# A change to a kernel

A Trainium2 kernel in raw Bass. Each change is traced through the code before it is run; then its result is given, and at the end why.

## The inputs

The reference program's inputs, by name, type and shape:

~~~text
L0_attn_hidden_states: float32 [8, 512, 128]
L0_attn_in_proj_w: float32 [512, 128]
L0_attn_conv_w: float32 [256, 1, 4]
L0_attn_conv_bias: float32 [256]
L0_attn_x_proj_w: float32 [40, 256]
L0_attn_dt_proj_w: float32 [256, 8]
L0_attn_dt_proj_bias: float32 [256]
L0_attn_A_log: float32 [256, 16]
L0_attn_D_skip: float32 [256]
L0_attn_convb_w: float32 [256, 1, 4]
L0_attn_convb_bias: float32 [256]
L0_attn_x_proj_b_w: float32 [40, 256]
L0_attn_dt_proj_b_w: float32 [256, 8]
L0_attn_dt_proj_b_bias: float32 [256]
L0_attn_A_b_log: float32 [256, 16]
L0_attn_D_b_skip: float32 [256]
L0_attn_out_proj_w: float32 [128, 256]
L0_ffn_weight: float32 [128, 128]
~~~

## The kernel

This version passes the check below. Parts that the changes do not touch are left out, as marked.

~~~python
from contextlib import ExitStack
import numpy as np
import concourse.bass as bass
from concourse import mybir
F32 = mybir.dt.float32
ALU = mybir.AluOpType
ACT = mybir.ActivationFunctionType
AX = mybir.AxisListType
P = 128
NB, L, DM = 8, 512, 128
DI, NS, DR, TAPS = 256, 16, 8, 4
NH = DI // P
CB = 32
NJ = P // CB
NR = P // CB
NQ = NS // NR
SLOTS = NH * NQ
PER_B = 2 * SLOTS
NC = L // P
PAD = TAPS - 1
LN_EPS, Q_FLOOR, Q_POS, Q_NEG = 1e-5, 1e-5, 7.0, 8.0
ROUND = 12582912.0
DMA = 16
XC = 64
RING = 4
ACT_R = (0, 1, 2)
POOL_R = 3
NX = NQ - 1
SKIP_AT = 3
def build(nc, x, win_t, wz_t, conv_w, cols, xproj_t, dt_t, a_log, wout_t, ffn_w, had, ident_d, sum_sel_d, spread_d, out):
    ctx = ExitStack()
    with ctx:
        def sb(name, shape):
            return ctx.enter_context(nc.sbuf_tensor(name, shape, F32))
        def ps(name, shape):
            return ctx.enter_context(nc.psum_tensor(name, shape, F32))
        def sem(name):
            return ctx.enter_context(nc.semaphore(name))
# ... lines 39 to 50 left out
        ident = sb("ident", [P, P])
# ... lines 52 to 73 left out
        xdbl = [sb(f"xdbl{d}", [P, L]) for d in range(2)]
# ... lines 75 to 79 left out
        b_t = [sb(f"b_t{d}", [P, NC, NS]) for d in range(2)]
# ... lines 81 to 88 left out
        pb = ps("pb", [P, 2, L])
        d_scr = [nc.dram_tensor(f"d_scr{d}", [NH, P, L], F32, kind="Internal").ap() for d in range(2)]
        bc_scr = [nc.dram_tensor(f"bc_scr{d}", [2 * NS, L], F32, kind="Internal").ap() for d in range(2)]
# ... lines 92 to 108 left out
        xnt_ready = sem("xnt_ready")
# ... lines 110 to 115 left out
        xq_ready = sem("xq_ready")
        xqt_filled = sem("xqt_filled")
        xqt_ready = sem("xqt_ready")
        z_filled = sem("z_filled")
        z_tanh = sem("z_tanh")
        gate_ready = sem("gate_ready")
# ... lines 122 to 124 left out
        u_ready = sem("u_ready")
        xdbl_filled = sem("xdbl_filled")
        xdbl_ready = sem("xdbl_ready")
        bt_filled = sem("bt_filled")
        bt_ready = sem("bt_ready")
# ... lines 130 to 138 left out
        delta_ready = sem("delta_ready")
# ... lines 140 to 142 left out
        dut_ready = sem("dut_ready")
# ... lines 144 to 154 left out
        sum_done = sem("sum_done")
        y_read = sem("y_read")
        out_filled = sem("out_filled")
        out_ready = sem("out_ready")
        out_stored = sem("out_stored")
        block = ctx.enter_context(nc.Block())
        def wait(eng, s, count):
            if not isinstance(count, int) or count > 0:
                eng.wait_ge(s, count)
        def batches(eng, body):
# ... lines 165 to 167 left out
            body(NB - 1)
        def first(b):
            return isinstance(b, int) and b == 0
        def last(b):
            return isinstance(b, int) and b == NB - 1
        @block.sync
        def _(sp):
            def rows(ap, b):
                return ap[bass.ds(b, 1)].rearrange("b (c p) d -> p (b c) d", p=P)
            def load_x(b):
                src = rows(x, b)
                wait(sp, xn_ready, b)
                sp.dma_start(x_ln[:, :, :], src).then_inc(x_loaded, DMA)
# ... lines 181 to 184 left out
            def store_out(b):
                dst = rows(out, b)
                wait(sp, out_ready, b + 1)
                sp.dma_start(dst, x_res[:, :, :]).then_inc(out_stored, DMA)
            def store_bc(d, V):
                sp.wait_ge(xdbl_ready, V + 1)
                sp.dma_start(bc_scr[d], xdbl[d][DR:DR + 2 * NS, :]).then_inc(bc_stored, DMA)
            def load_bc(d, V):
                sp.wait_ge(bc_stored, DMA * (V + 1))
                for r in range(NR):
                    sp.dma_start(b_rep[d][CB * r:CB * (r + 1), :],
                                 bc_scr[d][r:r + 1, :].broadcast_to([CB, L])).then_inc(b_loaded[d], DMA)
                by_r = bc_scr[d][NS:2 * NS, :].rearrange("(q r) l -> r q l", r=NR)
                for r in range(NR):
                    sp.dma_start(c_rep[d][CB * r:CB * (r + 1), :, :],
                                 by_r[r:r + 1].broadcast_to([CB, NQ, L])).then_inc(c_loaded[d], DMA)
            def load_delta(d, h):
                by_j = d_scr[d][h].rearrange("(j p) l -> p j l", p=CB)
                for r in range(NR):
                    sp.dma_start(rep[d][h][CB * r:CB * (r + 1), :, :], by_j).then_inc(rep_loaded[d][h], DMA)
            def spread(d, V):
                store_bc(d, V)
                sp.wait_ge(delta_ready, V + 1)
                sp.dma_start(d_scr[d].rearrange("h p l -> p h l"), t_pos[:, :, :]).then_inc(delta_stored, DMA)
                load_bc(d, V)
# ... lines 210 to 213 left out
            for d in range(2):
                sp.dma_start(conv_wt[d][:, :, :], conv_w[d:d + 1].broadcast_to([P, TAPS, DI])).then_inc(conv_loaded, DMA)
            sp.dma_start(wz[:, :], wz_t).then_inc(w_loaded, DMA)
            sp.dma_start(col[:, :, :, :], cols).then_inc(w_loaded, DMA)
# ... lines 218 to 223 left out
            for d in range(2):
                sp.dma_start(xproj[d][:, :, 0:DR + 2 * NS], xproj_t[d]).then_inc(w_loaded, DMA)
                sp.dma_start(dtw[d][0:DR, :], dt_t[d]).then_inc(w_loaded, DMA)
            store_bc(0, 0)
            load_bc(0, 0)
# ... lines 229 to 231 left out
            load_delta(0, 0)
            sp.wait_ge(delta_ready, 1)
            sp.dma_start(d_scr[0][1], t_pos[:, 1, :]).then_inc(delta_stored, DMA)
            sp.wait_ge(delta_stored, DMA)
            load_delta(0, 1)
            def body(b):
                if not last(b):
                    load_x(b + 1)
                spread(1, 2 * b + 1)
                if not last(b):
                    spread(0, 2 * b + 2)
                if not first(b):
                    store_out(b - 1)
                load_res(b)
# ... lines 246 to 248 left out
        W_LOADS = 7 + 4
        WIN = hst[0][:, 0, 0:DI]
# ... lines 251 to 253 left out
        def _(act):
            act.dma_start(WIN, win_t).then_inc(conv_loaded, DMA)
            act.dma_start(fw, ffn_w).then_inc(conv_loaded, DMA)
            act.dma_start(ident[:, :], ident_d).then_inc(conv_loaded, DMA)
            def log_var(b):
                act.wait_ge(ln_step, 14 * b + 8)
                nc.scalar.activation(rstd[:, :], var[:, :], ACT.Ln).then_inc(rstd_guess, 1)
            def guess_rstd(b):
                act.wait_ge(rstd_guess, 2 * b + 1)
                nc.scalar.activation(rstd[:, :], rstd[:, :], ACT.Exp, scale=-0.5).then_inc(rstd_guess, 1)
            def normalize(b):
                act.wait_ge(ln_step, 14 * b + 14)
                for c in range(NC):
                    ins = nc.scalar.activation(xn[:, c, :], x_ln[:, c, :], ACT.Identity, bias=shift[:, c:c + 1], scale=rstd[:, c:c + 1])
                ins.then_inc(xn_ready, 1)
            def keep_xnt(b):
                act.wait_ge(xnt_filled, b + 1)
                wait(act, conv_filled, 4 * b)
                wait(act, z_filled, 2 * b)
                wait(act, kept_ready, b)
                nc.scalar.activation(xnt[:, PAD:PAD + L], pb[:, 0, :], ACT.Copy).then_inc(xnt_ready, 1)
            def keep_longer(b):
                act.wait_ge(xnt_ready, b + 1)
                wait(act, had_filled, b)
                nc.scalar.activation(xnt_kept[:, :], xnt[:, PAD:PAD + L], ACT.Copy).then_inc(kept_ready, 1)
            def keep_xqt(b):
                act.wait_ge(xqt_filled, b + 1)
                nc.scalar.activation(xqt[:, :], pb[:, 0, :], ACT.Copy).then_inc(xqt_ready, 1)
            def u_sigmoid(d, V, h):
                act.wait_ge(conv_filled, 2 * V + h + 1)
                wait(act, delta_ready, V)
                nc.scalar.activation(t_exp[:, h, :], pb[:, 1 - h, :], ACT.Tanh, bias=half_bias[:, d, h:h + 1], scale=0.5).then_inc(u_step, 1)
                act.wait_ge(u_step, 2 * V + h + 1)
                nc.scalar.activation(t_exp[:, h, :], t_exp[:, h, :], ACT.Copy, bias=0.5, scale=0.5).then_inc(u_sig, 1)
            def keep_xdbl(d, V):
                act.wait_ge(xdbl_filled, V + 1)
                wait(act, dt_filled, 2 * V - 2)
                wait(act, bc_stored, DMA * V - DMA)
                nc.scalar.activation(xdbl[d][0:XC, :], pb[0:XC, 1, :], ACT.Copy).then_inc(xdbl_ready, 1)
            def keep_bt(d, V):
                act.wait_ge(bt_filled, V + 1)
                wait(act, bm_pool, NX * (V - 1))
                nc.scalar.activation(b_t[d][:, :, :], pb[:, 0, 0:NC * NS].rearrange("p (c n) -> p c n", c=NC), ACT.Copy).then_inc(bt_ready, 1)
            def softplus_in(d, V):
                wait(act, u_ready, 2 * V + 2)
                wait(act, delta_stored, DMA * V)
                wait(act, du_ready, V)
                for n, h in enumerate((1, 0)):
                    act.wait_ge(dt_filled, 2 * V + n + 1)
                    nc.scalar.activation(t_exp[:, h, :], pb[:, h, :], ACT.Abs, bias=col[:, d, 1, h:h + 1]).then_inc(sp_step, 1)
                    nc.scalar.activation(t_pos[:, h, :], pb[:, h, :], ACT.Relu, bias=col[:, d, 1, h:h + 1]).then_inc(sp_step, 1)
            def first_softplus():
                act.wait_ge(u_ready, 2)
                act.wait_ge(dt_filled, 1)
                nc.scalar.activation(t_exp[:, 0, :], pb[:, 0, :], ACT.Abs, bias=col[:, 0, 1, 0:1]).then_inc(sp_step, 1)
# ... lines 309 to 311 left out
                act.wait_ge(first_step, 1)
                nc.scalar.activation(pb[:, 0, :], t_exp[:, 0, :], ACT.Copy, bias=1.0).then_inc(first_step, 1)
                act.wait_ge(dt_filled, 2)
                nc.scalar.activation(t_exp[:, 1, :], pb[:, 1, :], ACT.Abs, bias=col[:, 0, 1, 1:2]).then_inc(sp_step, 1)
# ... lines 316 to 318 left out
                act.wait_ge(sp_step, 5)
                nc.scalar.activation(pb[:, 1, :], t_exp[:, 1, :], ACT.Copy, bias=1.0).then_inc(sp_step, 1)
                act.wait_ge(first_step, 2)
                nc.scalar.activation(t_log[:, 0, :], pb[:, 0, :], ACT.Ln).then_inc(first_step, 1)
                act.wait_ge(sp_step, 6)
                nc.scalar.activation(t_log[:, 1, :], pb[:, 1, :], ACT.Ln).then_inc(log_ready, 1)
            def softplus_log(V):
                act.wait_ge(sp_step, 6 * V + 4)
                nc.scalar.activation(t_exp[:, :, :], t_exp[:, :, :], ACT.Exp, scale=-1.0).then_inc(sp_step, 1)
                act.wait_ge(sp_step, 6 * V + 5)
                nc.scalar.activation(pb[:, :, :], t_exp[:, :, :], ACT.Copy, bias=1.0).then_inc(sp_step, 1)
                act.wait_ge(sp_step, 6 * V + 6)
                wait(act, t_filled, NJ * (SLOTS * (V - 1) + NH))
                wait(act, dut_filled, 2 * V)
                nc.scalar.activation(t_log[:, :, :], pb[:, :, :], ACT.Ln).then_inc(log_ready, 1)
            def keep_dut(d, V, n):
                act.wait_ge(dut_filled, 2 * V + n + 1)
                wait(act, bm_pool, NX * (V - 1))
                nc.scalar.activation(du_t[d][:, 2 * n:2 * n + 2, :, :],
                                     pb[:, 1 - n, :].rearrange("p (c j e) -> p c j e", c=2, j=NH * NJ), ACT.Copy).then_inc(dut_ready, 1)
            def z_sigmoid(b):
                wait(act, y_read, 2 * b)
                for h in range(NH):
                    act.wait_ge(z_filled, 2 * b + h + 1)
                    nc.scalar.activation(gate[:, h, :], pb[:, h, :], ACT.Tanh, scale=0.5).then_inc(z_tanh, 1)
            def inputs_t(d, U, q, c):
                if c % 2 == 0:
                    act.wait_ge(dut_ready, 2 * U + c // 2 + 1)
                if c == 0:
                    act.wait_ge(bt_ready, U + 1)
                    wait(act, t_filled, NJ * (SLOTS * U + (4 if q == 3 else -2 if q == 1 else 0)))
                for r in ACT_R:
                    n = NR * q + r
                    ins = nc.scalar.activation(dbx_t[(NX * d + q - 1) % 2][:, c, :, r, :], du_t[d][:, c, :, :], ACT.Copy, scale=b_t[d][:, c, n:n + 1])
                if c == NC - 1:
                    ins.then_inc(bm_act, 1)
            def decays(b, d, s, p):
                S = PER_B * b + SLOTS * d + s
                q, h = divmod(s, NH)
                if p == 0 and q == 0:
                    act.wait_ge(rep_loaded[d][h], DMA * NR * (b + 1))
                wait(act, scan_done, NJ * S + 2 * p - 6)
                for j in (2 * p, 2 * p + 1):
                    nc.scalar.activation(da[s % 2][:, j, 1:L], rep[d][h][:, j, 1:L], ACT.Exp, scale=neg_a[:, d, h, j, q:q + 1]).then_inc(decay_done, 1)
# ... lines 363 to 366 left out
            act.wait_ge(w_loaded, DMA * W_LOADS)
            nc.scalar.activation(neg_a[:, :, :, :, :], neg_a[:, :, :, :, :], ACT.Exp).then_inc(a_exp, 1)
            act.wait_ge(weights_ready, 3)
            u_sigmoid(0, 0, 0)
            u_sigmoid(0, 0, 1)
            keep_xdbl(0, 0)
            first_softplus()
            act.wait_ge(bt_filled, 1)
            nc.scalar.activation(b_t[0][:, :, :], y[:, 1, 0:NC * NS].rearrange("p (c n) -> p c n", c=NC), ACT.Copy).then_inc(bt_ready, 1)
            keep_dut(0, 0, 0)
            keep_dut(0, 0, 1)
            inputs_t(0, 0, 1, 0)
            def unit(b, d):
                U = 2 * b + d
                V, e = U + 1, 1 - d
                nxt = d == 0 or not last(b)
                for s in range(SLOTS):
                    decays(b, d, s, 0)
                    if s == 0:
                        if d == 0 and not first(b):
                            keep_dut(d, U, 1)
                        inputs_t(d, U, 1, 1)
                    if s == 1:
                        inputs_t(d, U, 1, 3)
                        if nxt:
                            u_sigmoid(e, V, 1)
                    if s == 2:
                        if nxt:
                            keep_xdbl(e, V)
                        if d == 0 and not first(b):
                            keep_xqt(b - 1)
                        inputs_t(d, U, 2, 2)
                        if nxt:
                            keep_bt(e, V)
                    if s == 3 and nxt:
                        softplus_log(V)
                        if d == 0 and not last(b):
                            log_var(b + 1)
                    if s in (4, 5):
                        inputs_t(d, U, 3, 2 * (s - 4))
                    if s == 6 and d == 0 and not last(b):
                        normalize(b + 1)
                    if s == 7 and d == 0:
                        if not last(b):
                            keep_xnt(b + 1)
                        keep_dut(e, V, 0)
                    decays(b, d, s, 1)
                    if s == 0:
                        inputs_t(d, U, 1, 2)
                        if nxt:
                            u_sigmoid(e, V, 0)
                    if s == 1:
                        inputs_t(d, U, 2, 0)
                        inputs_t(d, U, 2, 1)
                    if s == 2:
                        inputs_t(d, U, 2, 3)
                        if nxt:
                            softplus_in(e, V)
                    if s == 3 and d == 0 and not last(b):
                        guess_rstd(b + 1)
                    if s in (4, 5):
                        inputs_t(d, U, 3, 2 * (s - 4) + 1)
                    if s == 5 and d == 0:
                        z_sigmoid(b)
                    if s == 6 and d == 0:
                        keep_longer(b)
                    if s == 7 and nxt:
                        keep_dut(e, V, 1 - d)
                        inputs_t(e, V, 1, 0)
            def body(b):
                unit(b, 0)
                unit(b, 1)
            batches(act, body)
            keep_xqt(NB - 1)
        @block.vector
        def _(dve):
            def statistics(b):
                dve.wait_ge(x_loaded, DMA * (b + 1))
                wait(dve, xn_ready, b)
                for c in range(NC):
                    ins = nc.vector.bn_stats(stats[:, c, :], x_ln[:, c, :])
                ins.then_inc(stats_ready, 1)
            def token_max(b):
                dve.wait_ge(had_filled, b + 1)
                wait(dve, xq_ready, b)
                xh = pb[:, 0, :].rearrange("p (c i) -> p c i", c=NC)
                nc.vector.tensor_reduce(amax[:, :], xh, AX.X, ALU.max, apply_absolute_value=True).then_inc(amax_ready, 1)
            def quantize(b):
                dve.wait_ge(q_step, b + 1)
                nc.vector.reciprocal(qinv[:, :], qscale[:, :]).then_inc(qinv_ready, 1)
                dve.wait_ge(qinv_ready, b + 1)
                wait(dve, xqt_filled, b)
                for c in range(NC):
                    at = slice(P * c, P * (c + 1))
                    ins = nc.vector.tensor_scalar(pb[:, 0, at], pb[:, 0, at], qinv[:, c:c + 1], ROUND, ALU.mult, ALU.add)
                ins.then_inc(xq_step, 1)
                dve.wait_ge(xq_step, 2 * b + 1)
                nc.vector.tensor_scalar(pb[:, 0, :], pb[:, 0, :], ROUND, Q_POS, ALU.subtract, ALU.min).then_inc(xq_step, 1)
                dve.wait_ge(xq_step, 2 * b + 2)
                for c in range(NC):
                    ins = nc.vector.tensor_scalar(xq[:, c, :], pb[:, 0, P * c:P * (c + 1)], -Q_NEG, qscale[:, c:c + 1], ALU.max, ALU.mult)
                ins.then_inc(xq_ready, 1)
            def gates(b, h):
                dve.wait_ge(z_tanh, 2 * b + h + 1)
                nc.vector.scalar_tensor_tensor(gate[:, h, :], gate[:, h, :], 1.0, pb[:, h, :], ALU.add, ALU.mult).then_inc(gate_ready, 1)
            def make_u(d, V, h):
                dve.wait_ge(u_sig, 2 * V + h + 1)
                wait(dve, sum_done, SLOTS * (V - 2) + SKIP_AT)
                nc.vector.scalar_tensor_tensor(u[d][:, h, :], pb[:, 1 - h, :], col[:, d, 0, h:h + 1], t_exp[:, h, :], ALU.add, ALU.mult).then_inc(u_ready, 1)
            def log1p(V):
                dve.wait_ge(log_ready, V + 1)
                nc.vector.scalar_tensor_tensor(pb[:, :, :], pb[:, :, :], 1.0, t_log[:, :, :], ALU.subtract, ALU.subtract).then_inc(cor_step, 1)
                dve.wait_ge(cor_step, 2 * V + 1)
                nc.vector.scalar_tensor_tensor(pb[:, :, :], pb[:, :, :], 0.0, t_exp[:, :, :], ALU.max, ALU.subtract).then_inc(cor_step, 1)
            def delta(V):
                dve.wait_ge(cor_step, 2 * V + 2)
                nc.vector.tensor_tensor(t_pos[:, :, :], t_pos[:, :, :], pb[:, :, :], ALU.subtract).then_inc(delta_ready, 1)
            def times_b(b, d, s, p):
                S = PER_B * b + SLOTS * d + s
# ... lines 486 to 490 left out
            def scan(b, d, s, p):
                S = PER_B * b + SLOTS * d + s
                if s < NH:
                    times_b(b, d, s, p)
                    dve.wait_ge(b_scaled, 2 * NH * (2 * b + d) + 2 * s + p + 1)
                if p == 0:
                    wait(dve, sum_done, S - RING + 1)
                for j in (2 * p, 2 * p + 1):
                    dve.wait_ge(t_filled, NJ * S + j + 1)
                    dve.wait_ge(decay_done, NJ * S + j + 1)
                    nc.vector.tensor_tensor_scan(hst[s % RING][:, j, :], da[s % 2][:, j, :], b_ps[:, j, :],
                                                 0.0, ALU.mult, ALU.add).then_inc(scan_done, 1)
            def gate_y(b, h):
                dve.wait_ge(sum_done, PER_B * (b + 1) - NH + h + 1)
                dve.wait_ge(gate_ready, 2 * b + 2)
                nc.vector.tensor_tensor(y_gated[:, h, :], y[:, h, :], gate[:, h, :], ALU.mult).then_inc(y_read, 1)
            def add_residual(b, at):
                dve.wait_ge(out_filled, b + 1)
                dve.wait_ge(xres_loaded, DMA * (b + 1))
                nc.vector.tensor_tensor(x_res[:, :, :], at.rearrange("p (c o) -> p c o", c=NC), x_res[:, :, :], ALU.add).then_inc(out_ready, 1)
            statistics(0)
            for n in range(2):
                nc.vector.memset(da[n][:, :, 0:1], 0.0).then_inc(zeroed, 1)
            dve.wait_ge(conv_loaded, DMA * 5)
            for d in range(2):
                nc.vector.tensor_tensor(conv_wt[d][:, :, :], conv_wt[d][:, :, :], hst[0][:, 0:1, 0:DI].broadcast_to([P, TAPS, DI]), ALU.mult).then_inc(weights_ready, 1)
            dve.wait_ge(w_loaded, DMA * W_LOADS)
            nc.vector.tensor_scalar(half_bias[:, :, :], col[:, :, 0, :], 0.5, None, ALU.mult).then_inc(weights_ready, 1)
            for d in range(2):
                for h in range(NH):
                    nc.vector.tensor_scalar(skip[:, d, h, :], ident[:, :], col[:, d, 2, h:h + 1], None, ALU.mult).then_inc(set_step, 1)
            nc.vector.tensor_scalar(wout[:, :, :], wout[:, :, :], 0.5, None, ALU.mult).then_inc(weights_ready, 1)
            nc.vector.tensor_reduce(fcol[:, 0:1], fw, AX.X, ALU.add, apply_absolute_value=True).then_inc(set_step, 1)
            dve.wait_ge(set_step, 5)
            nc.vector.tensor_scalar(fcol[:, 1:2], fcol[:, 0:1], 1.0 / DM, Q_FLOOR, ALU.mult, ALU.max).then_inc(set_step, 1)
# ... lines 526 to 547 left out
            nc.vector.scalar_tensor_tensor(pb[:, 1, :], pb[:, 1, :], 1.0, t_log[:, 1, :], ALU.subtract, ALU.subtract).then_inc(cor_step, 1)
            dve.wait_ge(cor_step, 1)
            nc.vector.scalar_tensor_tensor(pb[:, 1, :], pb[:, 1, :], 0.0, t_exp[:, 1, :], ALU.max, ALU.subtract).then_inc(cor_step, 1)
            dve.wait_ge(cor_step, 2)
            nc.vector.tensor_tensor(t_pos[:, 1, :], t_pos[:, 1, :], pb[:, 1, :], ALU.subtract).then_inc(delta_ready, 1)
            def unit(b, d):
                U = 2 * b + d
                V, e = U + 1, 1 - d
                nxt = d == 0 or not last(b)
                for s in range(SLOTS):
                    scan(b, d, s, 0)
                    if s == 0 and nxt:
                        make_u(e, V, 0)
                    if s == 1 and d == 0 and not first(b):
                        gate_y(b - 1, 1)
                    if s == 3 and nxt:
                        log1p(V)
                    if s == 5:
                        if d == 0:
                            gates(b, 0)
                            gates(b, 1)
                        else:
                            token_max(b)
                    if s == 6 and d == 1:
                        quantize(b)
                    scan(b, d, s, 1)
                    if s == 0:
                        if nxt:
                            make_u(e, V, 1)
                        if d == 0 and not first(b):
                            gate_y(b - 1, 0)
                    if s == 1 and d == 0 and not last(b):
                        statistics(b + 1)
                    if s == 3 and nxt:
                        delta(V)
                    if s == 5 and d == 1 and not first(b):
                        add_residual(b - 1, pb[:, 1, :])
            def body(b):
                unit(b, 0)
                unit(b, 1)
            batches(dve, body)
            gate_y(NB - 1, 0)
            gate_y(NB - 1, 1)
            add_residual(NB - 1, pb[:, 1, :])
        @block.gpsimd
        def _(pool):
            def states_times_c(b, d, s, p):
                S = PER_B * b + SLOTS * d + s
                q, h = divmod(s, NH)
                pool.wait_ge(scan_done, NJ * S + 2 * p + 2)
                if s == 0 and p == 0:
                    pool.wait_ge(c_loaded[d], DMA * NR * (b + 1))
                two = slice(2 * p, 2 * p + 2)
                nc.gpsimd.tensor_tensor(hst[s % RING][:, two, :], hst[s % RING][:, two, :], c_rep[d][:, q:q + 1, :].broadcast_to([P, 2, L]), ALU.mult).then_inc(prod_done, 1)
            def inputs_free(U, q):
                pool.wait_ge(dut_ready, 2 * U + 2)
                pool.wait_ge(bt_ready, U + 1)
                wait(pool, t_filled, NJ * (SLOTS * U + (4 if q == 3 else -2 if q == 1 else 0)))
            def inputs_t(d, q):
                n = NR * q + POOL_R
                by_c = b_t[d][:, :, n:n + 1].unsqueeze(3).broadcast_to([P, NC, NH * NJ, CB])
                nc.gpsimd.tensor_tensor(dbx_t[(NX * d + q - 1) % 2][:, :, :, POOL_R, :], du_t[d][:, :, :, :], by_c, ALU.mult).then_inc(bm_pool, 1)
            def make_du(d, V):
                pool.wait_ge(delta_ready, V + 1)
                pool.wait_ge(u_ready, 2 * V + 2)
                wait(pool, dut_filled, 2 * V)
                nc.gpsimd.tensor_tensor(du[:, :, :], t_pos[:, :, :], u[d][:, :, :], ALU.mult).then_inc(du_ready, 1)
            def moments(b):
                pool.wait_ge(stats_ready, b + 1)
                nc.gpsimd.tensor_tensor(msum[:, :], stats[:, :, 1], stats[:, :, 4], ALU.add).then_inc(ln_step, 1)
                nc.gpsimd.tensor_tensor(mdiff[:, :], stats[:, :, 1], stats[:, :, 4], ALU.subtract).then_inc(ln_step, 1)
                nc.gpsimd.tensor_tensor(var[:, :], stats[:, :, 2], stats[:, :, 5], ALU.add).then_inc(ln_step, 1)
                pool.wait_ge(ln_step, 14 * b + 3)
                nc.gpsimd.tensor_tensor(mdiff[:, :], mdiff[:, :], mdiff[:, :], ALU.mult).then_inc(ln_step, 1)
                nc.gpsimd.tensor_scalar(var[:, :], var[:, :], 1.0 / DM, LN_EPS, ALU.mult, ALU.add).then_inc(ln_step, 1)
                nc.gpsimd.tensor_scalar(msum[:, :], msum[:, :], -0.5, None, ALU.mult).then_inc(ln_step, 1)
                pool.wait_ge(ln_step, 14 * b + 4)
                nc.gpsimd.tensor_tensor(mdiff[:, :], mdiff[:, :], const[:, 0, :], ALU.mult).then_inc(ln_step, 1)
                pool.wait_ge(ln_step, 14 * b + 7)
                nc.gpsimd.tensor_tensor(var[:, :], var[:, :], mdiff[:, :], ALU.add).then_inc(ln_step, 1)
            def refine(b):
                pool.wait_ge(rstd_guess, 2 * b + 2)
                nc.gpsimd.tensor_tensor(shift[:, :], rstd[:, :], rstd[:, :], ALU.mult).then_inc(ln_step, 1)
                nc.gpsimd.tensor_tensor(var[:, :], var[:, :], const[:, 2, :], ALU.mult).then_inc(ln_step, 1)
                pool.wait_ge(ln_step, 14 * b + 10)
                nc.gpsimd.tensor_tensor(shift[:, :], shift[:, :], var[:, :], ALU.mult).then_inc(ln_step, 1)
                pool.wait_ge(ln_step, 14 * b + 11)
                nc.gpsimd.tensor_tensor(shift[:, :], const[:, 1, :], shift[:, :], ALU.subtract).then_inc(ln_step, 1)
                pool.wait_ge(ln_step, 14 * b + 12)
                nc.gpsimd.tensor_tensor(rstd[:, :], rstd[:, :], shift[:, :], ALU.mult).then_inc(ln_step, 1)
                pool.wait_ge(ln_step, 14 * b + 13)
                nc.gpsimd.tensor_tensor(shift[:, :], msum[:, :], rstd[:, :], ALU.mult).then_inc(ln_step, 1)
            def max_known(b):
                pool.wait_ge(amax_ready, b + 1)
            def scales(b):
                nc.gpsimd.tensor_scalar(qscale[:, :], amax[:, :], Q_FLOOR, 1.0 / Q_POS, ALU.max, ALU.mult).then_inc(q_step, 1)
            for n, value in enumerate((0.25, 1.5, 0.5)):
# ... lines 645 to 654 left out
            nc.gpsimd.tensor_tensor(du[:, 0, :], t_pos[:, 0, :], u[0][:, 0, :], ALU.mult).then_inc(first_du, 1)
            pool.wait_ge(delta_ready, 1)
            nc.gpsimd.tensor_tensor(du[:, 1, :], t_pos[:, 1, :], u[0][:, 1, :], ALU.mult).then_inc(du_ready, 1)
            inputs_free(0, 1)
            inputs_t(0, 1)
            def unit(b, d):
                U = 2 * b + d
                V, e = U + 1, 1 - d
                nxt = d == 0 or not last(b)
                for s in range(SLOTS):
                    states_times_c(b, d, s, 0)
                    if s == 1:
                        inputs_free(U, 2)
                        inputs_t(d, 2)
                    if s == 3:
                        inputs_free(U, 3)
                        inputs_t(d, 3)
                    if s == 4 and nxt:
                        make_du(e, V)
                    if s == 7 and nxt:
                        inputs_free(V, 1)
                        inputs_t(e, 1)
                    if s == 5 and d == 1:
                        max_known(b)
                    states_times_c(b, d, s, 1)
                    if s == 5 and d == 1:
                        scales(b)
                    if d == 0 and not last(b):
                        if s == 1:
                            moments(b + 1)
                        if s == 4:
                            refine(b + 1)
            def body(b):
                unit(b, 0)
                unit(b, 1)
            batches(pool, body)
        @block.tensor
        def _(pe):
            mm = nc.tensor.matmul
            tr = nc.tensor.transpose
            def conv(d, V, h, taps, free, count):
                wait(pe, free, count)
                for k in taps:
                    end = 2 * PAD + L - k
                    window = xnt[:, end - 1:end - 1 - L:-1] if d else xnt[:, k:k + L]
                    ins = mm(pb[:, 1 - h, :], conv_wt[d][:, k, P * h:P * (h + 1)], window, start=k == 0, stop=k == TAPS - 1)
                if TAPS - 1 in taps:
                    ins.then_inc(conv_filled, 1)
            def x_proj(d, V):
                pe.wait_ge(u_ready, 2 * V + 2)
                for h in range(NH):
                    ins = mm(pb[0:XC, 1, :], xproj[d][:, h, :], u[d][:, h, :], start=h == 0, stop=h == NH - 1)
                ins.then_inc(xdbl_filled, 1)
            def b_transposed(d, V, free, count):
                pe.wait_ge(xdbl_ready, V + 1)
                wait(pe, free, count)
                for c in range(NC):
                    ins = mm(pb[:, 0, NS * c:NS * (c + 1)], xdbl[d][0:XC, P * c:P * (c + 1)], ident[0:XC, DR:DR + NS], start=True, stop=True)
                ins.then_inc(bt_filled, 1)
            def steps(d, h, free, count):
                pe.wait_ge(free, count)
                mm(pb[:, h, :], dtw[d][0:XC, P * h:P * (h + 1)], xdbl[d][0:XC, :], start=True, stop=True).then_inc(dt_filled, 1)
            def du_transposed(V, n, free, count):
                pe.wait_ge(du_ready, V + 1)
                wait(pe, free, count)
                for c in (2 * n, 2 * n + 1):
                    for h in range(NH):
                        at = DI * (c - 2 * n) + P * h
                        ins = tr(pb[:, 1 - n, at:at + P], du[:, h, P * c:P * (c + 1)], ident[:, :])
                ins.then_inc(dut_filled, 1)
            def transpose_xn(b, free, count):
                pe.wait_ge(xn_ready, b + 1)
                wait(pe, free, count)
                for c in range(NC):
                    ins = tr(pb[:, 0, P * c:P * (c + 1)], xn[:, c, :], ident[:, :])
                ins.then_inc(xnt_filled, 1)
            def hadamard(b, free, count):
                pe.wait_ge(kept_ready, b + 1)
                pe.wait_ge(free, count)
                for c in range(NC):
                    ins = mm(pb[:, 0, P * c:P * (c + 1)], xnt_kept[:, P * c:P * (c + 1)], hadm[:, :], start=True, stop=True)
                ins.then_inc(had_filled, 1)
            def transpose_xq(b, free, count):
                pe.wait_ge(xq_ready, b + 1)
                pe.wait_ge(free, count)
                for c in range(NC):
                    ins = tr(pb[:, 0, P * c:P * (c + 1)], xq[:, c, :], ident[:, :])
                ins.then_inc(xqt_filled, 1)
            def z_proj(b, h, free, count):
                pe.wait_ge(xnt_ready, b + 1)
                pe.wait_ge(free, count)
                mm(pb[:, h, :], wz[:, P * h:P * (h + 1)], xnt[:, PAD:PAD + L], start=True, stop=True).then_inc(z_filled, 1)
            def project(b, cs, free, count):
                pe.wait_ge(y_read, 2 * b + 2)
                pe.wait_ge(xqt_ready, b + 1)
                pe.wait_ge(free, count)
                for c in cs:
                    at = slice(P * c, P * (c + 1))
                    mm(pb[:, 1, at], xqt[:, at], wq_t[:, :], start=True, stop=False)
                    for h in range(NH):
                        ins = mm(pb[:, 1, at], y_gated[:, h, at], wout[:, h, :], start=False, stop=h == NH - 1)
                if NC - 1 in cs:
                    ins.then_inc(out_filled, 1)
# ... lines 758 to 762 left out
            def inputs(b, d, s, p):
                S = PER_B * b + SLOTS * d + s
                q, h = divmod(s, NH)
                if q == 0:
                    pe.wait_ge(du_ready, 2 * b + d + 1)
                    copies(S, h, p)
                    return
                if h == 0 and p == 0:
                    pe.wait_ge(bm_act, NX * (2 * b + d) + q)
                    pe.wait_ge(bm_pool, NX * (2 * b + d) + q)
                for j in (2 * p, 2 * p + 1):
                    wait(pe, scan_done, NJ * (S - 1) + j + 1)
                    for c in range(NC):
                        ins = tr(b_ps[:, j, P * c:P * (c + 1)], dbx_t[(NX * d + q - 1) % 2][:, c, NJ * h + j, :, :].rearrange("p r e -> p (r e)"), ident[:, :])
                    ins.then_inc(t_filled, 1)
            def skip_products(b, d):
                step = slice(None, None, -1 if d else 1)
                pe.wait_ge(u_ready, 2 * (2 * b + d) + 2)
                for h in range(NH):
                    mm(y[:, h, :], skip[:, d, h, :], u[d][:, h, step], start=False, stop=False, skip_group_check=True)
            def sum_states(b, d, s):
                S = PER_B * b + SLOTS * d + s
                q, h = divmod(s, NH)
                step = slice(None, None, -1 if d else 1)
                if q == 0 and d == 0:
                    wait(pe, y_read, 2 * b - 1 + h)
                pe.wait_ge(prod_done, 2 * S + 2)
                for j in range(NJ):
                    ins = mm(y[CB * j:CB * (j + 1), h, :], sum_sel[:, :], hst[s % RING][:, j, step],
                             start=d == 0 and q == 0, stop=d == 1 and q == NQ - 1, skip_group_check=True)
                ins.then_inc(sum_done, 1)
            pe.wait_ge(conv_loaded, DMA * 5)
            pe.wait_ge(zeroed, 8)
            transpose_xn(0, xn_ready, 1)
            pe.wait_ge(weights_ready, 2)
            pe.wait_ge(xnt_ready, 1)
            conv(0, 0, 0, range(TAPS), xnt_ready, 1)
            conv(0, 0, 1, range(TAPS), xnt_ready, 1)
            pe.wait_ge(fw_ready, 1)
            tr(y[:, 0, 0:DM], ft, ident[:, :]).then_inc(fwt_filled, 1)
            pe.wait_ge(w_loaded, DMA * W_LOADS)
            pe.wait_ge(weights_ready, 5)
# ... lines 805 to 817 left out
            pe.wait_ge(fwt_read, 1)
            pe.wait_ge(bt_ready, 1)
            def unit(b, d):
                U = 2 * b + d
                V, e = U + 1, 1 - d
                nxt = d == 0 or not last(b)
                def next_inputs(s, p):
                    if s < SLOTS - 1:
                        inputs(b, d, s + 1, p)
                    elif nxt:
                        inputs(b + d, e, 0, p)
                for s in range(SLOTS):
                    next_inputs(s, 0)
                    if s == 1 and nxt:
                        if d == 0 and not first(b):
                            b_transposed(e, V, xqt_ready, b)
                        else:
                            b_transposed(e, V, u_ready, 2 * V + 2)
                        steps(e, 1, xdbl_ready, V + 1)
                    if s == SKIP_AT:
                        skip_products(b, d)
                    if s == 4:
                        if d == 0:
                            z_proj(b, 0, delta_ready, V + 1)
                            z_proj(b, 1, delta_ready, V + 1)
                        elif nxt:
                            hadamard(b, delta_ready, V + 1)
                        else:
                            hadamard(b, dut_ready, 2 * U + 2)
                    if s == 5 and d == 1 and not first(b):
                        project(b - 1, (2, 3), xqt_ready, b)
                    if s == 6:
                        if d == 0 and last(b):
                            du_transposed(V, 1, gate_ready, 2 * b + 1)
                        elif d == 0:
                            du_transposed(V, 1, xnt_ready, b + 2)
                        elif nxt:
                            du_transposed(V, 0, out_ready, b)
                    if s == 7 and not last(b):
                        conv(d, U + 2, 1, range(TAPS), dut_ready, 2 * V + 2)
                    next_inputs(s, 1)
                    if s == 0:
                        if nxt:
                            x_proj(e, V)
                        if d == 0 and not first(b):
                            transpose_xq(b - 1, u_ready, 2 * V + 2)
                    if s == 1 and nxt:
                        steps(e, 0, bt_ready, V + 1)
                    if s == 4 and d == 1 and not first(b):
                        if nxt:
                            project(b - 1, (0, 1), delta_ready, V + 1)
                        else:
                            project(b - 1, (0, 1), dut_ready, 2 * U + 1)
                    if s == 5 and d == 0:
                        if not last(b):
                            transpose_xn(b + 1, gate_ready, 2 * b + 1)
                        du_transposed(V, 0, gate_ready, 2 * b + 2)
                    if s == 6 and nxt:
                        if d == 1:
                            du_transposed(V, 1, xq_ready, b + 1)
                    if s == 6 and not last(b):
                        if d == 0:
                            pe.wait_ge(xnt_ready, b + 2)
                        conv(d, U + 2, 0, range(TAPS), dut_ready, 2 * V + 1)
                    if s > 0:
                        sum_states(b, d, s - 1)
                    elif d == 1:
                        sum_states(b, 0, SLOTS - 1)
                    elif not first(b):
                        sum_states(b - 1, 1, SLOTS - 1)
            def body(b):
                unit(b, 0)
                unit(b, 1)
            batches(pe, body)
            transpose_xq(NB - 1, xq_ready, NB)
            sum_states(NB - 1, 1, SLOTS - 1)
            project(NB - 1, range(NC), out_ready, NB - 1)
def constants():
# ... lines 896 to 899 left out
    ident = np.eye(P, dtype=np.float32)
    sum_sel = np.tile(np.eye(CB, dtype=np.float32), (NR, 1))
    return had, ident, sum_sel, np.ascontiguousarray(np.tile(sum_sel.T, (NJ, 1)))
def kernel(**inputs):
# ... lines 904 to 908 left out
    def halves(a):
        return np.moveaxis(a.reshape(NH, P, *a.shape[1:]), 0, 1)
    had, ident, sum_sel, spread_sel = constants()
# ... lines 912 to 926 left out
    args = [nc.dram_tensor(k, a.shape, F32, kind="ExternalInput").ap() for k, a in arrays.items()]
    out = nc.dram_tensor("out", [NB, L, DM], F32, kind="ExternalOutput").ap()
# ... lines 929 to 932 left out
~~~

## The check

Each version is built for the chip and then run in the instruction-level simulator with its race detector on. The run must end, and the outputs must be finite and agree with the reference within bounds. A version can fail by a data race, a semaphore race, a deadlock, NaN or inf, wrong values, a read of memory that it has not written, or a refusal by the build. The simulator fills memory that was never written with NaN and refuses most reads of bytes that still belong to an earlier tile. The race detector takes semaphore waits and drains, with what follows from them, as order. Queue order serves between TensorE's matmuls and transposes, except in the row-tile case below; on another engine it does not order a compute instruction's write after an earlier compute instruction's read, whatever the distance. It also counts as data races, when nothing orders them, two engines on one PSUM bank and 32-partition quadrant, reads included; two matmuls from different row tiles of one tiling mode into one bank and quadrant; and two Pool instructions in which different Q7 cores both read or both write the same 16 partitions, the cores being counted from each operand's start partition. A wait on an engine's compute instruction covers its earlier compute instructions. Most reads of SBUF or PSUM bytes last written under another tensor's name are refused, padding included.

## Change 1, to the kernel above

~~~diff
--- before.py
+++ after.py
@@ -194,6 +194,7 @@
                 for r in range(NR):
                     sp.dma_start(b_rep[d][CB * r:CB * (r + 1), :],
                                  bc_scr[d][r:r + 1, :].broadcast_to([CB, L])).then_inc(b_loaded[d], DMA)
+                wait(sp, sum_done, SLOTS * (V - 1))
                 by_r = bc_scr[d][NS:2 * NS, :].rearrange("(q r) l -> r q l", r=NR)
                 for r in range(NR):
                     sp.dma_start(c_rep[d][CB * r:CB * (r + 1), :, :],
@@ -376,6 +377,7 @@
             keep_dut(0, 0, 0)
             keep_dut(0, 0, 1)
             inputs_t(0, 0, 1, 0)
+            inputs_t(0, 0, 1, 1)
             def unit(b, d):
                 U = 2 * b + d
                 V, e = U + 1, 1 - d
@@ -383,56 +385,60 @@
                 for s in range(SLOTS):
                     decays(b, d, s, 0)
                     if s == 0:
-                        if d == 0 and not first(b):
+                        if nxt:
+                            u_sigmoid(e, V, 0)
+                        if d == 1 or not first(b):
                             keep_dut(d, U, 1)
-                        inputs_t(d, U, 1, 1)
                     if s == 1:
                         inputs_t(d, U, 1, 3)
                         if nxt:
                             u_sigmoid(e, V, 1)
                     if s == 2:
+                        inputs_t(d, U, 2, 1)
                         if nxt:
                             keep_xdbl(e, V)
+                    if s == 3:
+                        if nxt:
+                            softplus_log(V)
+                        if d == 0 and not last(b):
+                            log_var(b + 1)
+                        inputs_t(d, U, 2, 2)
+                    if s == 4:
+                        inputs_t(d, U, 3, 0)
                         if d == 0 and not first(b):
                             keep_xqt(b - 1)
-                        inputs_t(d, U, 2, 2)
                         if nxt:
                             keep_bt(e, V)
-                    if s == 3 and nxt:
-                        softplus_log(V)
-                        if d == 0 and not last(b):
-                            log_var(b + 1)
-                    if s in (4, 5):
-                        inputs_t(d, U, 3, 2 * (s - 4))
+                    if s == 5:
+                        if d == 0:
+                            z_sigmoid(b)
+                        inputs_t(d, U, 3, 2)
                     if s == 6 and d == 0 and not last(b):
                         normalize(b + 1)
-                    if s == 7 and d == 0:
-                        if not last(b):
-                            keep_xnt(b + 1)
+                    if s == 7 and nxt:
                         keep_dut(e, V, 0)
+                        inputs_t(e, V, 1, 0)
                     decays(b, d, s, 1)
                     if s == 0:
                         inputs_t(d, U, 1, 2)
-                        if nxt:
-                            u_sigmoid(e, V, 0)
                     if s == 1:
                         inputs_t(d, U, 2, 0)
-                        inputs_t(d, U, 2, 1)
-                    if s == 2:
+                    if s == 2 and nxt:
+                        softplus_in(e, V)
+                    if s == 3:
+                        if d == 0 and not last(b):
+                            guess_rstd(b + 1)
                         inputs_t(d, U, 2, 3)
-                        if nxt:
-                            softplus_in(e, V)
-                    if s == 3 and d == 0 and not last(b):
-                        guess_rstd(b + 1)
-                    if s in (4, 5):
-                        inputs_t(d, U, 3, 2 * (s - 4) + 1)
-                    if s == 5 and d == 0:
-                        z_sigmoid(b)
-                    if s == 6 and d == 0:
-                        keep_longer(b)
+                    if s == 4:
+                        inputs_t(d, U, 3, 1)
+                    if s == 5:
+                        inputs_t(d, U, 3, 3)
+                        if d == 0:
+                            keep_longer(b)
+                    if s == 6 and d == 0 and not last(b):
+                        keep_xnt(b + 1)
                     if s == 7 and nxt:
-                        keep_dut(e, V, 1 - d)
-                        inputs_t(e, V, 1, 0)
+                        inputs_t(e, V, 1, 1)
             def body(b):
                 unit(b, 0)
                 unit(b, 1)
@@ -557,31 +563,32 @@
                 for s in range(SLOTS):
                     scan(b, d, s, 0)
                     if s == 0 and nxt:
-                        make_u(e, V, 0)
+                        if d == 0 and first(b):
+                            make_u(e, V, 0)
+                        make_u(e, V, 1)
                     if s == 1 and d == 0 and not first(b):
                         gate_y(b - 1, 1)
-                    if s == 3 and nxt:
+                    if s == 2 and nxt:
                         log1p(V)
-                    if s == 5:
-                        if d == 0:
-                            gates(b, 0)
-                            gates(b, 1)
-                        else:
-                            token_max(b)
-                    if s == 6 and d == 1:
-                        quantize(b)
-                    scan(b, d, s, 1)
-                    if s == 0:
-                        if nxt:
-                            make_u(e, V, 1)
-                        if d == 0 and not first(b):
-                            gate_y(b - 1, 0)
-                    if s == 1 and d == 0 and not last(b):
-                        statistics(b + 1)
-                    if s == 3 and nxt:
-                        delta(V)
                     if s == 5 and d == 1 and not first(b):
                         add_residual(b - 1, pb[:, 1, :])
+                    scan(b, d, s, 1)
+                    if s == 0 and d == 0:
+                        if not first(b):
+                            gate_y(b - 1, 0)
+                        if not last(b):
+                            statistics(b + 1)
+                    if s == 2 and nxt:
+                        delta(V)
+                    if s == 3 and d == 1:
+                        token_max(b)
+                    if s == 4 and d == 0:
+                        gates(b, 0)
+                        gates(b, 1)
+                    if s == 5 and d == 1:
+                        quantize(b)
+                    if s == 7 and not last(b):
+                        make_u(d, U + 2, 0)
             def body(b):
                 unit(b, 0)
                 unit(b, 1)
@@ -674,15 +681,14 @@
                     if s == 7 and nxt:
                         inputs_free(V, 1)
                         inputs_t(e, 1)
-                    if s == 5 and d == 1:
+                    if s == 4 and d == 1:
                         max_known(b)
+                        scales(b)
                     states_times_c(b, d, s, 1)
-                    if s == 5 and d == 1:
-                        scales(b)
                     if d == 0 and not last(b):
-                        if s == 1:
+                        if s == 0:
                             moments(b + 1)
-                        if s == 4:
+                        if s == 3:
                             refine(b + 1)
             def body(b):
                 unit(b, 0)
@@ -828,57 +834,58 @@
                         inputs(b + d, e, 0, p)
                 for s in range(SLOTS):
                     next_inputs(s, 0)
-                    if s == 1 and nxt:
+                    if s == 0 and nxt:
+                        x_proj(e, V)
+                    if s == 3:
                         if d == 0 and not first(b):
-                            b_transposed(e, V, xqt_ready, b)
-                        else:
-                            b_transposed(e, V, u_ready, 2 * V + 2)
-                        steps(e, 1, xdbl_ready, V + 1)
-                    if s == SKIP_AT:
+                            transpose_xq(b - 1, delta_ready, V + 1)
+                        if nxt:
+                            b_transposed(e, V, delta_ready, V + 1)
+                        if d == 1:
+                            if nxt:
+                                hadamard(b, delta_ready, V + 1)
+                            else:
+                                hadamard(b, dut_ready, 2 * U + 2)
                         skip_products(b, d)
-                    if s == 4:
-                        if d == 0:
-                            z_proj(b, 0, delta_ready, V + 1)
-                            z_proj(b, 1, delta_ready, V + 1)
-                        elif nxt:
-                            hadamard(b, delta_ready, V + 1)
-                        else:
-                            hadamard(b, dut_ready, 2 * U + 2)
-                    if s == 5 and d == 1 and not first(b):
-                        project(b - 1, (2, 3), xqt_ready, b)
-                    if s == 6:
-                        if d == 0 and last(b):
-                            du_transposed(V, 1, gate_ready, 2 * b + 1)
-                        elif d == 0:
-                            du_transposed(V, 1, xnt_ready, b + 2)
-                        elif nxt:
-                            du_transposed(V, 0, out_ready, b)
-                    if s == 7 and not last(b):
-                        conv(d, U + 2, 1, range(TAPS), dut_ready, 2 * V + 2)
-                    next_inputs(s, 1)
-                    if s == 0:
-                        if nxt:
-                            x_proj(e, V)
-                        if d == 0 and not first(b):
-                            transpose_xq(b - 1, u_ready, 2 * V + 2)
-                    if s == 1 and nxt:
-                        steps(e, 0, bt_ready, V + 1)
                     if s == 4 and d == 1 and not first(b):
                         if nxt:
-                            project(b - 1, (0, 1), delta_ready, V + 1)
+                            project(b - 1, (0, 1), bt_ready, V + 1)
                         else:
                             project(b - 1, (0, 1), dut_ready, 2 * U + 1)
-                    if s == 5 and d == 0:
-                        if not last(b):
-                            transpose_xn(b + 1, gate_ready, 2 * b + 1)
-                        du_transposed(V, 0, gate_ready, 2 * b + 2)
-                    if s == 6 and nxt:
-                        if d == 1:
-                            du_transposed(V, 1, xq_ready, b + 1)
+                    if s == 5 and d == 0 and not last(b):
+                        transpose_xn(b + 1, gate_ready, 2 * b + 1)
                     if s == 6 and not last(b):
                         if d == 0:
                             pe.wait_ge(xnt_ready, b + 2)
                         conv(d, U + 2, 0, range(TAPS), dut_ready, 2 * V + 1)
+                    if s == 7 and not last(b):
+                        conv(d, U + 2, 1, range(TAPS), dut_ready, 2 * V + 2)
+                    next_inputs(s, 1)
+                    if s == 0 and nxt:
+                        steps(e, 1, xdbl_ready, V + 1)
+                        steps(e, 0, xdbl_ready, V + 1)
+                    if s == 3 and d == 0:
+                        if first(b):
+                            z_proj(b, 0, delta_ready, V + 1)
+                        else:
+                            z_proj(b, 0, xqt_ready, b)
+                        z_proj(b, 1, bt_ready, V + 1)
+                    if s == 4 and d == 1 and not first(b):
+                        project(b - 1, (2, 3), xqt_ready, b)
+                    if s == 5 and nxt:
+                        if d == 0:
+                            du_transposed(V, 0, gate_ready, 2 * b + 2)
+                        elif first(b):
+                            du_transposed(V, 0, bt_ready, V + 1)
+                        else:
+                            du_transposed(V, 0, out_ready, b)
+                    if s == 6 and nxt:
+                        if d == 1:
+                            du_transposed(V, 1, xq_ready, b + 1)
+                        elif last(b):
+                            du_transposed(V, 1, gate_ready, 2 * b + 1)
+                        else:
+                            du_transposed(V, 1, xnt_ready, b + 2)
                     if s > 0:
                         sum_states(b, d, s - 1)
                     elif d == 1:
~~~

### Trace

1. Diff, in order.
   - SP `load_bc`: adds a wait on `sum_done` before the `c_rep[d]` loads.
   - ACT prologue: adds `inputs_t(0, 0, 1, 1)`.
   - ACT `unit`: moves `u_sigmoid`, `keep_dut`, `keep_xqt`, `keep_bt`, `z_sigmoid`, `keep_xnt`, `keep_longer` and the `inputs_t` pieces (pb banks 0 and 1, `b_t`, `dbx_t`, `t_exp`).
   - DVE `unit`: `make_u(.., 0)` goes to slot 7 of the unit before; `log1p`/`delta` to slot 2, `token_max` to 3, `gates` to 4, `quantize` to 5.
   - Pool: `scales`, `moments` and `refine` come earlier.
   - PE `unit`: `x_proj` and `steps` go to slot 0; `transpose_xq`, `b_transposed`, `hadamard` and `z_proj` to slot 3; `project` to 4; several of the `free` arguments are new.
   - The helper bodies on PE and ACT are not altered.

2. SP wait. For V=0 the count is -8 and for V=1 it is 0, both skipped. For V=2 it is 8, for V=15 it is 112. `c_rep[d]` is read by Pool in unit V-2. `sum_done` at 8(V-1) covers all slots through unit V-2, and each `sum_states` waits `prod_done` at 2S+2. PE issues the last of those sums in slot 0 of unit V-1, and nothing before that on PE needs this DMA. The old `c_rep` readers are covered and there is no cycle.

3. Can slot 0 hang? PE: `next_inputs(0,0)`, `x_proj` (u_ready 2V+2), `next_inputs(0,1)`, then `steps` waiting `xdbl_ready` V+1. ACT reaches `keep_xdbl` in slot 2 after `decays(2,0)`. With S=8U+2 that needs scan_done 32U+2, which is slot 0's first two scans. DVE does these before `make_u(e,V,1)`. That `make_u` needs ACT's slot 1 `u_sigmoid`, which sits behind `decays(1,0)` needing 32U-2. The body of `copies` is left out. The chain advances on printed lines.

4. Across the unit boundary, PE slot 7 `conv(.., 1)` waits dut_ready 2V+2, supplied by ACT's `keep_dut(d, U, 1)` in the next unit's slot 0. Before it come `decays(0,0)`, needing scan_done 32(U+1)-6, and `u_sigmoid(.., 0)`, needing the slot 6 conv. Both are already issued. DVE's `make_u(d, U+2, 0)` after slot 7 needs only that sigmoid and sum_done 8U+3. This closes too.

5. Slot 2/3: DVE `log1p(V)` waits ACT `softplus_log`, after `decays(3,0)` needing 32U+6 (slot 1, two scans), already run. Its t_filled count 4(8U+2) covers slots 0 and 1, filled by PE slot 0. PE slot 3 `next_inputs(3,0)` waits bm_act 3U+2, raised after `decays(3,1)` needing 32U+8. That is slots 0 and 1. No hang.

6. Layer norm: `statistics(b+1)` in slot 0, `moments` slot 0, `log_var` slot 3, `guess_rstd` slot 3, `refine` slot 3, `normalize` slot 6, `transpose_xn` PE slot 5. ACT's `decays(6,0)` needs slot 4's first two scans. PE filled slot 4 in slot 3, so PE blocked in slot 5 does not hold ACT back.

7. Bank 0 in slot 3. Is the B transpose kept before bank 0 is written again? The helper is unchanged: `ins = mm(pb[:, 0, NS * c:NS * (c + 1)], ...)`, bank 0, columns 0 to 63. The reader is `nc.scalar.activation(b_t[d][:, :, :], pb[:, 0, 0:NC * NS]...)`, after `act.wait_ge(bt_filled, V + 1)`.
   Unit (0,0), V=1, PE queue: `b_transposed(e, V, delta_ready, 2)`; `skip_products`; `next_inputs(3,1)`; `z_proj(0, 0, delta_ready, 2)`; `z_proj(0, 1, bt_ready, 2)`.
   The first `z_proj` writes `pb[:, 0, :]`, all 512 columns of bank 0. Its waits are xnt_ready 1 and delta_ready 2, both already met by then. The wait on bt_ready comes only before the second `z_proj`, which writes bank 1.

8. Could something else order that pair? ACT runs `keep_bt` in slot 4, after `decays(4,0)` and `inputs_t(0,0,3,0)`. Between `b_transposed` and `z_proj` PE passes `next_inputs(3,1)`, whose waits are on scan_done for slot 3, j=2,3. Those scans need ACT's `decays(3,1)`, which precedes `keep_bt` in ACT's queue, so they do not imply that `keep_bt` has finished. In the old code `z_proj` waited delta_ready with `b_transposed` back in slot 1, `steps(e, 0, bt_ready, V + 1)` having waited for the keep in between. That `bt_ready` wait is now `xdbl_ready`. The ACT read and the PE write touch the same bytes and bank with no order.

9. Middle trip, unit (b,0), b>0: `transpose_xq(b - 1, ...)` fills bank 0, then `b_transposed(e, V, delta_ready, V + 1)` writes columns 0 to 63 of the same bank directly. `keep_xqt` waits xqt_filled only and runs in ACT slot 4. The old argument `xqt_ready, b` guarded this and is gone. Unit (b,1): `b_transposed` is followed directly by `hadamard(b, delta_ready, V + 1)`, again all of bank 0 before `keep_bt`. The last unit has no `b_transposed`, so it is free of this pair.
   The new gates (`z_proj(b, 1, bt_ready, ..)`, `project(.., (0, 1), bt_ready, ..)`) protect bank 1, where the B transpose does not lie.

10. Other places, briefly. `steps(e, 0, xdbl_ready, ..)` overwrites bank 0 after u_ready 2V+2, which covers the `make_u(.., 1)` read. `du_transposed(V, 0, ..)` writes bank 1: for d=0 gate_ready 2b+2 covers z half 1, and for d=1 out_ready b covers the residual read. `dbx_t` for q=1 of V waits t_filled 4(8V-2), through slot 5 of the unit before, the last user of that buffer.

11. Weighing. No hang appears on the printed lines. The Trainium skill's PSUM page says two engines on one bank and quadrant need a semaphore between them, and the same pair here also overlaps in bytes. Values would go wrong as well (`b_t` taking z or Hadamard data), but the unordered accesses come first, already in unit (0,0), slots 3 and 4. The forecast is a data race on `pb` bank 0 between `keep_bt` and `z_proj`, repeated later with `hadamard` and `keep_xqt`.

Verdict before the run: it fails with a data race (chance of passing: 3 in 100).

### Result

The version failed with a data race.

~~~text
PsumBankConflict: PSUM bank conflict (core 0): PE WRITE(pb) and the earlier Activation READ(pb) both use PSUM bank 6, partitions 0-31, and nothing orders them: the earlier instruction is Activation instruction #89 and engine PE is only synchronized with Activation instructions through #83.
Prior Instruction I-412 : ACT Activation wait:S[bt_filled]>=2 out=[dt.float32@b_t1_set:[[64, 128], [1, 64]]] in=[dt.float32@pb_set:[[1024, 128], [1, 64]], 0, 1, 0] func=ActivationFunctionType.Copy  update:S[bt_ready]++1
Current Instruction I-3340 :  PE Matmult wait:S[delta_ready]>=2 out=[dt.float32@pb_set:[[1024, 128], [1, 512]]] in=[dt.float32@xnt_set+3:[[518, 128], [1, 512]], dt.float32@wz_set:[[256, 128], [1, 128]]] start_tensor_calc=True stop_tensor_calc=True tile_size=(128, 128) tile_position=(0, 0)  update:S[z_filled]++1
~~~

## Trying a fix

Steps 7 and 8: Activation #89 is `keep_bt`, bt_filled>=2; the PE write is `z_proj(0, 0)`, delta_ready>=2, synchronized only through #83. Every new `bt_ready` gate guards bank 1, so the B transpose and its read belong there; this also cures step 9's `keep_xqt` and `hadamard` pairs.

~~~diff
--- before.py
+++ after.py
@@ -295,5 +295,5 @@
                 act.wait_ge(bt_filled, V + 1)
                 wait(act, bm_pool, NX * (V - 1))
-                nc.scalar.activation(b_t[d][:, :, :], pb[:, 0, 0:NC * NS].rearrange("p (c n) -> p c n", c=NC), ACT.Copy).then_inc(bt_ready, 1)
+                nc.scalar.activation(b_t[d][:, :, :], pb[:, 1, 0:NC * NS].rearrange("p (c n) -> p c n", c=NC), ACT.Copy).then_inc(bt_ready, 1)
             def softplus_in(d, V):
                 wait(act, u_ready, 2 * V + 2)
@@ -716,5 +716,5 @@
                 wait(pe, free, count)
                 for c in range(NC):
-                    ins = mm(pb[:, 0, NS * c:NS * (c + 1)], xdbl[d][0:XC, P * c:P * (c + 1)], ident[0:XC, DR:DR + NS], start=True, stop=True)
+                    ins = mm(pb[:, 1, NS * c:NS * (c + 1)], xdbl[d][0:XC, P * c:P * (c + 1)], ident[0:XC, DR:DR + NS], start=True, stop=True)
                 ins.then_inc(bt_filled, 1)
             def steps(d, h, free, count):
~~~

`delta_ready` frees bank 1 before the transpose. The next bank 1 writers, `z_proj(b, 1)`, `project(b - 1, (0, 1))` and, in unit (0,1), `du_transposed(V, 0)`, wait for `bt_ready`. Bank 0 keeps `xqt_ready` and `delta_ready`. No count changes, and ACT reaches `keep_bt` without needing PE past slot 3. The remaining risk is a second fault in the moved schedule or in the left-out prologue; the printed order looks closed, so a pass is likely. Chance of passing: 88 in 100.

The patched version passed the check.

The pass confirms that the B transpose in bank 1 is ordered under the new schedule, left-out prologue included; the patched version was not run on a chip. The patch cures the fault: it adds no wait and gives up no moved line or overlap of change 1. Its two hunks belong together, as writer and reader of the same bytes, and no run tested either alone.

## Why change 1 failed

The rule comes from the message and from the Trainium skill's PSUM page: ACT and TensorE accesses to one bank and quadrant need a semaphore between them. In the old kernel the next bank 0 write was `steps(e, 0, bt_ready, V + 1)`, which itself waited for the keep. A chip would be exposed too, to a collision or to z values copied into `b_t` (not run).

The trace in hindsight. The forecast was right. Steps 7 and 8 decided it, and both hold. Step 3 leaned on the left-out body of `copies` and said so. The result settles the pair in unit (0,0). The later faults of step 9, `transpose_xq` then `b_transposed` before `keep_xqt`, and `hadamard` before `keep_bt`, are not named by the message, and no run showed them. The patched version has neither, because the B transpose no longer uses bank 0. Step 9's remark that the new `bt_ready` gates protect bank 1 pointed to the repair.

To carry over. When a reordering moves PSUM writers or changes the semaphore passed to them as `free`, list the writes and reads of each bank in the new order. Check that each write is ordered, by its own wait or by an earlier one, after the last read of that same bank by another engine. An unchanged `free` argument is not enough: `hadamard(b, delta_ready, V + 1)` kept its argument and lost its safety when `b_transposed` came to stand just before it.
